# Finishing layer 0 by groups of four tiles inside the slot loop, with layer 1's normalisation and splits started early and h1 moved

A Trainium2 kernel in raw Bass, reviewed for correctness before it was run.

## The reference

~~~python
import numpy as np
import jax
import jax.numpy as jnp
def _softmax(x, axis=-1):
    return jax.nn.softmax(x, axis=axis)
def _gelu(x):
    return jax.nn.gelu(x, approximate=True)
def _silu(x):
    return jax.nn.silu(x)
def _sigmoid(x):
    return jax.nn.sigmoid(x)
def _layernorm(x, axis=-1, eps=1e-05):
    m = jnp.mean(x, axis=axis, keepdims=True)
    v = jnp.var(x, axis=axis, keepdims=True)
    return (x - m) / jnp.sqrt(v + eps)
def _scatter_add(tgt, idx, src, axis=0):
    return tgt.at[idx].add(src)
def _segment_sum(src, seg, n):
    return jax.ops.segment_sum(src, seg, n)
kernel_name = 'mk_adj_preln_d4_adj_r2_5a9217'
def setup_inputs(seed: int=0):
    np.random.seed(seed)
    _w = jnp.asarray
    def _rec_inputs():
        import jax
        import jax.numpy as jnp
        _gk = jax.random.key(seed)
        x = 0.0002141 + 1 * jax.random.normal(jax.random.fold_in(_gk, 1), (2048, 128), jnp.float32)
        _a = jax.random.bernoulli(jax.random.fold_in(_gk, 2), 0.000976562, (2048, 2048))
        _af = _a.astype(jnp.float32)
        adj = _af
        return (x, adj)
    x, adj = _rec_inputs()
    def _L0_gnn_setup():
        import jax, jax.numpy as jnp
        import numpy as np
        N = 3072
        IN_F = 128
        OUT_F = 128
        H = 4
        OUT_PER_HEAD = OUT_F // H
        ALPHA = 0.2
        NEG_BIG = -9000000000000000.0
        key = jax.random.key(seed)
        k1, k2, k3, k4 = jax.random.split(key, 4)
        h_mat = jax.random.normal(k1, (N, IN_F), dtype=jnp.float32)
        adj = (jax.random.uniform(k2, (N, N)) < 0.05).astype(jnp.float32)
        weight = jax.random.normal(k3, (IN_F, H * OUT_PER_HEAD), dtype=jnp.float32) * (1.0 / np.sqrt(IN_F))
        att_weight = jax.random.normal(k4, (H, 2 * OUT_PER_HEAD), dtype=jnp.float32) * (1.0 / np.sqrt(OUT_PER_HEAD))
        return {'h_mat': h_mat, 'adj': adj, 'weight': weight, 'att_weight': att_weight}
    _L0_gnn_all = _L0_gnn_setup()
    _L0_gnn_in = {k: v for k, v in _L0_gnn_all.items() if k in ('weight', 'att_weight')}
    del _L0_gnn_all
    def _L1_gnn_setup():
        import jax, jax.numpy as jnp
        import numpy as np
        N, E, D = (4096, 4096, 128)
        key = jax.random.key(seed)
        k1, k2 = jax.random.split(key)
        X = jax.random.normal(k1, (N, D), dtype=jnp.float32)
        H = jax.random.uniform(k2, (N, E), dtype=jnp.float32)
        return {'X': X, 'H': H}
    _L1_gnn_all = _L1_gnn_setup()
    _L1_gnn_in = {k: v for k, v in _L1_gnn_all.items() if k in ()}
    del _L1_gnn_all
    def _L2_gnn_setup():
        import jax, jax.numpy as jnp
        import numpy as np
        N, C_IN, C_OUT, K = (4096, 128, 128, 3)
        key = jax.random.key(seed)
        k1, k2, k3 = jax.random.split(key, 3)
        x = jax.random.normal(k1, (N, C_IN), dtype=jnp.float32)
        L = jax.random.normal(k2, (N, N), dtype=jnp.float32) / np.sqrt(N).astype(np.float32)
        W = jax.random.normal(k3, (K, C_OUT, C_IN), dtype=jnp.float32) / np.sqrt(C_IN).astype(np.float32)
        return {'x': x, 'L': L, 'W': W}
    _L2_gnn_all = _L2_gnn_setup()
    _L2_gnn_in = {k: v for k, v in _L2_gnn_all.items() if k in ('W',)}
    del _L2_gnn_all
    def _L3_gnn_setup():
        import jax, jax.numpy as jnp
        import numpy as np
        N_NODE = 2048
        N_FEA_IN = 128
        N_FEA_OUT = 128
        key = jax.random.key(seed)
        k_x, k_a, k_w, k_att = jax.random.split(key, 4)
        stdv_w = 1.0 / np.sqrt(N_FEA_OUT)
        stdv_a = 1.0 / np.sqrt(2 * N_FEA_OUT)
        X = jax.random.normal(k_x, (N_NODE, N_FEA_IN), dtype=jnp.float32)
        A = jax.random.uniform(k_a, (N_NODE, N_NODE), dtype=jnp.float32)
        W = jax.random.uniform(k_w, (N_FEA_IN, N_FEA_OUT), minval=-stdv_w, maxval=stdv_w, dtype=jnp.float32)
        a = jax.random.uniform(k_att, (1, 2 * N_FEA_OUT), minval=-stdv_a, maxval=stdv_a, dtype=jnp.float32)
        return {'X': X, 'A': A, 'W': W, 'a': a}
    _L3_gnn_all = _L3_gnn_setup()
    _L3_gnn_in = {k: v for k, v in _L3_gnn_all.items() if k in ('W', 'a')}
    del _L3_gnn_all
    return {'x': x, 'adj': adj, 'L0_gnn_weight': _L0_gnn_in['weight'], 'L0_gnn_att_weight': _L0_gnn_in['att_weight'], 'L2_gnn_W': _L2_gnn_in['W'], 'L3_gnn_W': _L3_gnn_in['W'], 'L3_gnn_a': _L3_gnn_in['a']}
def reference(x, adj, L0_gnn_weight, L0_gnn_att_weight, L2_gnn_W, L3_gnn_W, L3_gnn_a):
    import jax
    import jax.numpy as jnp
    def _L0_gnn_ref(h_mat, adj, weight, att_weight):
        import jax, jax.numpy as jnp
        import numpy as np
        N = 3072
        IN_F = 128
        OUT_F = 128
        H = 4
        OUT_PER_HEAD = OUT_F // H
        ALPHA = 0.2
        NEG_BIG = -9000000000000000.0
        n = h_mat.shape[0]
        wh = jnp.matmul(h_mat, weight).reshape(n, H, OUT_PER_HEAD)
        a_src = att_weight[:, :OUT_PER_HEAD]
        a_dst = att_weight[:, OUT_PER_HEAD:]
        logit_parent = jnp.einsum('nhf,hf->nh', wh, a_src)
        logit_child = jnp.einsum('nhf,hf->nh', wh, a_dst)
        e = jax.nn.leaky_relu(logit_parent[:, None, :] + logit_child[None, :, :], ALPHA)
        att = jnp.where(adj[..., None] > 0, e, NEG_BIG)
        att = jax.nn.softmax(att, axis=1)
        h_prime = jnp.einsum('njh,jhf->nhf', att, wh)
        return h_prime.reshape(n, -1)
    def _L1_gnn_ref(X, H):
        import jax, jax.numpy as jnp
        import numpy as np
        N, E, D = (4096, 4096, 128)
        msg = jnp.matmul(H.T, X)
        inv_deg = 1.0 / H.sum(axis=0)
        inv_deg = jnp.where(jnp.isinf(inv_deg), 0.0, inv_deg)
        return msg * inv_deg[:, None]
    def _L2_gnn_ref(x, L, W):
        import jax, jax.numpy as jnp
        import numpy as np
        N, C_IN, C_OUT, K = (4096, 128, 128, 3)
        k = W.shape[0]
        T0 = x
        T1 = L @ x
        out = T0 @ W[0].T
        if k > 1:
            out = out + T1 @ W[1].T
        for j in range(2, k):
            T2 = 2.0 * (L @ T1) - T0
            out = out + T2 @ W[j].T
            T0, T1 = (T1, T2)
        return out
    def _L3_gnn_ref(X, A, W, a):
        import jax, jax.numpy as jnp
        import numpy as np
        N_NODE = 2048
        N_FEA_IN = 128
        N_FEA_OUT = 128
        XW = jnp.matmul(X, W)
        f = W.shape[1]
        s_col = jnp.matmul(XW, a[0, :f])
        s_row = jnp.matmul(XW, a[0, f:])
        Z1 = jax.nn.leaky_relu(s_row[:, None] + s_col[None, :], negative_slope=0.01)
        den = jnp.exp(Z1)
        num = jnp.matmul(A, den)
        att = jnp.where(num != 0, den / jnp.where(num != 0, num, 1.0), 0.0)
        H = jnp.matmul(A, jnp.matmul(att, XW))
        return H
    h = jnp.maximum(_layernorm(x, axis=-1), 0.0)
    x = x + _L0_gnn_ref(h, adj, L0_gnn_weight, L0_gnn_att_weight)
    h = jnp.maximum(_layernorm(x, axis=-1), 0.0)
    x = x + _L1_gnn_ref(h, adj)
    h = jnp.maximum(_layernorm(x, axis=-1), 0.0)
    x = x + _L2_gnn_ref(h, adj, L2_gnn_W)
    h = jnp.maximum(_layernorm(x, axis=-1), 0.0)
    x = x + _L3_gnn_ref(h, adj, L3_gnn_W, L3_gnn_a)
    return x
_drawn_inputs = setup_inputs
def setup_inputs(seed=0):
    import zlib
    import numpy as np
    out = dict(_drawn_inputs(seed))
    spreads = {}
    factors = {'L0_gnn_att_weight': 3.122}
    for name, (base, spread) in spreads.items():
        noise = np.random.default_rng([zlib.crc32(name.encode()), seed]).standard_normal(out[name].shape)
        drawn = base * np.exp(spread * noise) if base else spread * noise
        out[name] = jnp.asarray(drawn.astype(out[name].dtype))
    for name, factor in factors.items():
        out[name] = (out[name] * factor).astype(out[name].dtype)
    return out
~~~

## The kernel before

This version passed the check below.

Parts that the change does not touch are left out, as marked.

~~~python
import math
import concourse.bass as bass
from concourse import mybir
from contextlib import ExitStack
F32 = mybir.dt.float32
F32R = mybir.dt.float32r
I32 = mybir.dt.int32
BF16 = mybir.dt.bfloat16
ALU = mybir.AluOpType
ACT = mybir.ActivationFunctionType
AX_X = mybir.AxisListType.X
P = 128
N = 2048
T = N // P
D = 128
H = 4
F = D // H
F1 = F + 1
HALF = N // 2
HT = T // 2
GT = 4
NG = T // GT
BANK = 512
PW = 3 * D + 2
PC = 3 * D + 1
WC = H * F1 + H
WP = D + 2 * H
PG = -(-T // 3)
CHUNKS = ((0, 6), (6, 13), (13, 16))
HP = P // 2
JW = CHUNKS[2][0]
NC = len(CHUNKS)
EPS = 1e-5
TAYLOR = 11
HALVINGS = 3
TINY = 1.2e-38
KB = 1024
LOW = 1.25
def gnn_stack(nc, x, adj, w0, att0, w2, w3, a3, out):
    ctx = ExitStack()
    with ctx:
        def at(name, kb, shape, dt=F32):
            return nc.alloc_sbuf_tensor_at(name, shape, dt, offset=int((kb + LOW) * KB))
        def sem(name):
            return ctx.enter_context(nc.semaphore(name))
        A = at("A", 0, [P, T, N], BF16)
        ATr = at("ATr", 0, [P, T, HALF], F32R)
        AT = at("AT", 64, [P, T, N], BF16)
        X = at("X", 128, [P, T, D])
        WX = at("WX", 136, [P, T, WC])
        WH = WX[:, :, 0:H * F1].rearrange("p t (h f) -> p t h f", f=F1)
        B = 144.5
# ... lines 53 to 71 left out
        O = at("O", B + 57, [P, T, H, F1])
# ... lines 73 to 75 left out
        G = [at(f"G_{b}", B + 4 * b, [P, T, P], BF16) for b in range(2)]
        zc = [at(f"zc_{b}", B + 8 + 6 * b, [P, NC, H, P]) for b in range(4)]
        wc = [at(f"wc_{b}", B + 32 + 1.75 * b, [P, NC, WC]) for b in range(4)]
        ATc = [at(f"ATc_{b}", B + 39 + 1.5 * b, [P, NC, P]) for b in range(2)]
        rows = [at(f"rows_{b}", B + 44 + 2 * b, [P, H * P]) for b in range(2)]
        tauT = at("tauT", B + 42.5, [T * H, P])
        tau = nc.dram_tensor("tau", (T * H, P), F32).ap()
        kept_G = nc.dram_tensor("kept_G", (T * P, T * P), BF16).ap()
        kept_A = nc.dram_tensor("kept_A", (T * P, NC * P), F32).ap()
        rest0 = at("rest0", B + 52, [P, 4, WC])
        vcol = at("vcol", B + 42, [P, T, H])
        tri = at("tri", B + 54.25, [P, P], BF16)
        some = at("some", B + 54.75, [P, T, T], BF16)
        whp = at("whp", B + 55.25, [P, T, 3, WC], BF16)
        Os = at("Os", B + 29, [P, T, H, F1])
        accs = [at(f"accs_{b}", B + 15.375 + 6.03125 * b, [P, GT, PC]) for b in range(2)]
        pcs2 = at("pcs2", 171.9375, [P, T, 2 * D], F32R)
        pcs = at("pcs", 187.9375, [P, T, PW], BF16)
        h1 = at("h1", 172, [P, T, D])
        h2 = [at(f"h2_{b}", 200 + 2 * b, [P, GT, D]) for b in range(2)]
        Ar = [at(f"Ar_{b}", 8 * b, [P, T, P], F32R) for b in range(4)]
        pcs1 = at("pcs1", 32, [P, T, 2 * D], F32R)
        ys = at("ys", 136, [P, T, 3 * D])
        sg = at("sg", B + 60, [P, GT, D])
        rest = at("rest", B + 62, [P, GT, D])
        hTs = [at(f"hTs_{b}", B + 64 + 2 * b, [P, BANK]) for b in range(2)]
        accs2 = [at(f"accs2_{b}", 48 + 4 * b, [P, GT, 2 * D]) for b in range(2)]
        hTs3 = [at(f"hTs3_{b}", 56 + 2 * b, [P, BANK]) for b in range(2)]
        h3 = [at(f"h3_{b}", 60 + 2 * b, [P, GT, D]) for b in range(2)]
        sg3 = at("sg3", 160, [P, GT, D])
        den_hi = [at(f"den_hi_{b}", 136 + 8 * b, [P, T, P], F32R) for b in range(2)]
# ... lines 107 to 116 left out
        XW = at("XW", 204, [P, T, D + 2])
        CR = XW[:, :, D:D + 2]
# ... lines 119 to 192 left out
        bank = [ctx.enter_context(nc.psum_tensor(f"bank{i}", [P, BANK], F32)) for i in range(8)]
# ... lines 194 to 307 left out
        CREDIT = {uv_free: 2, p_free: 2, oT_ready: 4, o_turned: 2, o_kept: 2, at_copied[0]: 2, at_copied[1]: 2, mm_copied: 2,
# ... lines 309 to 361 left out
        def _(sp):
# ... lines 363 to 374 left out
            def by_slots():
                for it in range(T):
                    if it >= 2:
                        sp.wait_ge(pc_ready, it + 3)
                    sp.dma_start(rows[it % 2][:, :], tau[H * it:H * it + H, :].rearrange("h p -> (h p)").partition_broadcast(P)
                                 ).then_inc(rows_loaded[it % 2], 16)
                    keep_one_hot(it)
                    if it > 0:
                        keep_adjacency(it - 1)
                keep_adjacency(T - 1)
                for b in range(2):
                    sp.wait_ge(g_kept[b], 16 * HT)
                    sp.wait_ge(a_kept[b], 16 * HT)
                sp.wait_ge(lone_ready, 1)
                sp.dma_start(kept_A.rearrange("(t p) c -> t p c", p=P)[:, P - 1, 0:P].rearrange("t i -> i t"), lone[:, :],
                             allow_slow_non_contiguous=True).then_inc(lone_kept, 16)
                sp.wait_ge(lone_kept, 16)
                sp.wait_ge(acc_used, 2 * NG + 2)
                fetch(0)
                fetch(1)
            def nothing_kept():
                for b in range(2):
                    sp.sem_inc(g3_loaded[b], 16)
                    sp.sem_inc(a3_loaded[b], 16)
            def keep_one_hot(it):
                sp.wait_ge(g_ready, 2 * it + 2)
                sp.dma_start(kept_G[P * it:P * it + P, :], G[it % 2][:, :, :].rearrange("p j s -> p (j s)")
                             ).then_inc(g_kept[it % 2], 16)
            def keep_adjacency(it):
                sp.wait_ge(e_copied, it + 3)
# ... lines 405 to 428 left out
        def _(pool):
# ... lines 430 to 442 left out
            def rstd_of(layer):
                for q in range(NG):
                    ts = slice(GT * q, GT * q + GT)
                    pool.wait_ge(var_ready, NG * layer + q + 1)
                    nc.gpsimd.tensor_tensor(rstd[:, ts], var[:, ts], power[:, ts], ALU.pow).then_inc(rstd_ready, 1)
            def diagonal(dst, col, n):
                if not isinstance(n, int) or n >= 2:
# ... lines 450 to 452 left out
                nc.gpsimd.tensor_tensor(dst[:, :].rearrange("p (t q) -> p t q", q=P),
                                        ident[:, :].unsqueeze(1).to_broadcast([P, 4, P]),
                                        col.unsqueeze(2).to_broadcast([P, 4, P]), ALU.mult).then_inc(diag_ready, 1)
            rstd_of(0)
            pool.wait_ge(logits_ready, 1)
# ... lines 458 to 506 left out
            def rstd_group(layer, q):
                ts = slice(GT * q, GT * q + GT)
                pool.wait_ge(var_ready, NG * layer + q + 1)
                nc.gpsimd.tensor_tensor(rstd[:, ts], var[:, ts], power[:, ts], ALU.pow).then_inc(rstd_ready, 1)
            def even_tile(t, done):
                pool.wait_ge(mm_bank, done)
# ... lines 513 to 527 left out
            def over_all3():
# ... lines 529 to 540 left out
                def z_step(jt, s=None):
                    for q in range(2):
# ... lines 543 to 546 left out
                        nc.gpsimd.tensor_tensor(zb[q][:, :, :],
                                                cB3[:, bass.ds(jt * P, P)].unsqueeze(1).to_broadcast([P, HT, P]),
                                                r3[:, HT * q:HT * q + HT].unsqueeze(2).to_broadcast([P, HT, P]),
                                                ALU.add).then_inc(z_ready, 1)
                def lo_step(s, jt, b):
                    for q in range(2):
                        pool.wait_ge(den_ready, 2 * s + q + 1)
                        qs = slice(HT * q, HT * q + HT)
                        nc.gpsimd.tensor_tensor(den_lo[b][:, qs, :], zb[q][:, :, :], den_hi[b][:, qs, :].bitcast(F32),
                                                ALU.subtract).then_inc(lo_ready, 1)
                    if isinstance(jt, int) and jt == T - 1:
                        if s == T - 1:
# ... lines 559 to 574 left out
        def _(act):
# ... lines 576 to 585 left out
            def second_half(it):
                act.wait_ge(at_bank[1], it + 1)
                nc.scalar.copy(AT[:, HT:T, P * it:P * it + P],
                               bankb[2 * (it % 2) + 1][:, :].rearrange("p (j i) -> p j i", j=HT)).then_inc(at_copied[1], 1)
            def turned(q):
                act.wait_ge(hT_banks, q + 1)
# ... lines 592 to 601 left out
            for it in range(4, T):
                second_half(it - 3)
                convert(it)
                if it == 9:
                    act.wait_ge(guard_ready, 1)
                    nc.scalar.activation(qcol[:, :, :], qcol[:, :, :], ACT.Exp, scale=-0.8).then_inc(exp0_ready, 1)
                    nc.scalar.activation(vcol[:, :, :], WX[:, :, H * F1:WC], ACT.Exp, scale=0.2).then_inc(exp0_ready, 1)
                    act.wait_ge(exp0_ready, 2)
                    nc.scalar.activation(WX[:, :, H * F1:WC], WX[:, :, H * F1:WC], ACT.Exp, scale=0.8).then_inc(exp0_ready, 1)
            for it in range(T - 3, T):
                second_half(it)
            def over_all():
# ... lines 614 to 617 left out
                with act.Fori(0, 2) as g:
                    for e in range(2):
                        for half in range(2):
# ... lines 621 to 625 left out
                                nc.scalar.copy((pmB, p2B)[k // 2][:, lo:lo + BANK], bank[4 + k % 2][:, :]).then_inc(bc_copied, 1)
                            act.wait_ge(bc_copied, 16 + 4 * u + 4)
                            act.wait_ge(cur_ready, 6 * g + 3 * e + 3)
                            hs = slice(HALF * half, HALF * half + HALF)
                            for jt in range(T):
                                act.wait_ge(uv_free, T * u + jt + 1)
                                nc.scalar.activation(ub[jt % 2][:, :], pmB[:, hs], ACT.Exp, bias=cc[e][:, jt:jt + 1]).then_inc(uv_ready, 1)
                                nc.scalar.activation(vb[jt % 2][:, :], p2B[:, hs], ACT.Exp, bias=cc2[e][:, jt:jt + 1]).then_inc(uv_ready, 1)
                            act.wait_ge(p_free, T * u + T + 2)
                            act.wait_ge(o_turned, u + 1)
                            nc.scalar.copy(oT[half][:, 0:BANK], bank[2 * half][0:F1, :])
                            nc.scalar.copy(oT[half][:, BANK:HALF], bank[2 * half + 1][0:F1, :]).then_inc(oT_ready, 1)
            def slot_copies(it, b):
                act.wait_ge(gathered, it + 3)
                act.wait_ge(pc_used, it + 1)
                nc.scalar.copy(wc[b][:, :, :].rearrange("p c w -> p (c w)"), bank[b % 2][:, 0:NC * WC]).then_inc(w_copied, 1)
                act.wait_ge(pc_ready, it + 3)
                if within(it, -2):
                    act.wait_ge(a_kept[b % 2], 8 * (it - b % 2))
                nc.scalar.copy(ATc[b % 2][:, :, :].rearrange("p c i -> p (c i)"),
                               bank[2 + b % 2][:, 0:NC * P]).then_inc(e_copied, 1)
            def copy_output(it):
                act.wait_ge(pc_used, it + 5)
                if not isinstance(it, int):
                    apart(act)
                nc.scalar.copy(Oc[:, bass.ds(it, 1), :, :].rearrange("p o h f -> p (o h f)"),
                               bank[7][:, 0:H * F1]).then_inc(oc_copied, 1)
            def previous_output(it, b):
                if not isinstance(it, int) or it > 0:
                    copy_output(it - 1)
            def by_slots():
                rounds(act, slot_copies, previous_output)
                copy_output(T - 1)
                for b in range(2):
                    act.wait_ge(g_kept[b], 16 * HT)
                    act.wait_ge(a_kept[b], 16 * HT)
                act.sem_inc(bc_copied, 48)
            choose(act, 0, by_slots, over_all)
            def products(dst, number, columns, turned=None, projected=None):
                for q in range(NG):
                    act.wait_ge(acc_used, NG * number + q + 1)
                    with act.Fori(0, GT // 2) as g:
                        for b in range(2):
                            act.wait_ge(mm_bank, T * number + GT * q + 2 * g + b + 1)
                            nc.scalar.copy(dst[q % 2][:, bass.ds(2 * g + b, 1), 0:columns].rearrange("p o n -> p (o n)"),
                                           bank[b][:, 0:columns]).then_inc(mm_copied, 1)
                    if turned is not None and q >= 1:
                        turned(q - 1)
                    if turned is not None and q >= 2:
# ... lines 675 to 712 left out
            def projected3(q):
                act.wait_ge(proj_banks, T + 2 * q + 1)
                nc.scalar.copy(XW[:, GT * q:GT * q + 3, :].rearrange("p t f -> p (t f)"), bank[4][:, 0:3 * (D + 2)])
                nc.scalar.copy(XW[:, GT * q + 3, :], bank[7][:, 0:D + 2]).then_inc(proj_ready, 1)
                act.wait_ge(proj_ready, T + q + 1)
                ts = slice(GT * q, GT * q + GT)
                nc.scalar.activation(q3[:, ts].unsqueeze(2), XW[:, ts, D:D + 1], ACT.Exp, scale=0.99).then_inc(q3_ready, 1)
                act.wait_ge(proj_banks, T + 2 * q + 2)
                js = slice(q * BANK, q * BANK + BANK)
                half, k = HP * (q % 2), BANK * (q // 2)
                nc.scalar.activation(qBw[half:half + HP, k:k + BANK], bank[5][half:half + HP, :], ACT.Exp, scale=0.99)
                nc.scalar.activation(qB3[:, js], bank[5][:, :], ACT.Exp, scale=0.99).then_inc(qt_ready, 1)
            for q in range(NG):
                act.wait_ge(shift_ready, q + 1)
                for t in range(GT * q, GT * q + GT):
                    last = nc.scalar.activation(h1[:, t, :], X[:, t, :], ACT.Relu, scale=rstd[:, t:t + 1],
                                                bias=var[:, t:t + 1])
                last.then_inc(h1_ready, 1)
            products(accs, 0, PC, turned_group(hTs, 1), projected2)
            wide_products(accs, 1)
            nc.scalar.preload_act_table_set("natural_log_exp_and_others")
            wide_products(accs2, 2, turned_group(hTs3, 2), projected3)
            for q in range(NG):
                act.wait_ge(bc_bank, 48 + q + 1)
                nc.scalar.copy(tB3[:, q * BANK:q * BANK + BANK], bank[6 - 4 * (q % 2)][:, :]).then_inc(bc_copied, 1)
            def broadcast_copies(n0):
                act.wait_ge(bc_copied, n0)
                for k in range(8):
                    act.wait_ge(bc_bank, n0 + k + 1)
                    nc.scalar.copy((cB3, rB3)[k // 4][:, (k % 4) * BANK:(k % 4 + 1) * BANK], bank[4 + k % 2][:, :]).then_inc(bc_copied, 1)
                act.wait_ge(bc_copied, n0 + 8)
            def over_all3():
# ... lines 745 to 748 left out
                def den_step(s, jt, b):
                    act.wait_ge(num_bank, 2 * s + 2)
                    for q in range(2):
# ... lines 752 to 754 left out
                        act.wait_ge(act_seq, 2 * s + q + 1)
                        nc.scalar.copy(den_hi[b][:, HT * q:HT * q + HT, :], z).then_inc(den_ready, 1)
                def dT_step(s, jt, b, half):
                    for c in range(2):
# ... lines 759 to 762 left out
                        nc.scalar.activation(dv[c][:, :], rB3[:, lo:lo + BANK], ACT.Exp, bias=c3s[:, bass.ds(jt, 1)],
                                             scale=0.01).then_inc(dT_ready, 1)
                    act.wait_ge(att_free, s + 1)
                    nc.scalar.copy(xwc[b][:, :], XW[:, bass.ds(jt, 1), 0:D].rearrange("p o f -> p (o f)")).then_inc(xw_cur, 1)
# ... lines 767 to 773 left out
            def inverse(it, b, c):
# ... lines 775 to 778 left out
                act.wait_ge(ln_ready, n + 1)
                nc.scalar.activation(yc[b][c][:, :], yc[b][c][:, :], ACT.Exp, scale=-1.0).then_inc(y_ready, 1)
            def keep3(it, b):
                act.wait_ge(att3_used, 4 * it + 12)
                if not isinstance(it, int):
                    apart(act)
                nc.scalar.activation(Un[:, bass.ds(it, 1), :].rearrange("p o f -> p (o f)"), bank[6 + b][:, 0:D], ACT.Copy,
                                     scale=um3[:, bass.ds(it, 1)]).then_inc(un3_kept, 1)
            def tile3(it, b):
                for c in range(4):
# ... lines 789 to 799 left out
        def _(pe):
# ... lines 801 to 820 left out
            def turn_h(q):
                pe.wait_ge(h_ready, q + 1)
                if q >= 2:
                    pe.wait_ge(hT_ready, q - 1)
# ... lines 825 to 930 left out
            def slot_output(it, b):
                pe.wait_ge(pc_ready, it + 5)
                pe.wait_ge(w_copied, it + 3)
                if not isinstance(it, int) or it > 0:
                    pe.wait_ge(oc_copied, it)
                for h in range(H):
                    for c in range(NC):
# ... lines 938 to 966 left out
            def wide_product(pieces, number, turn=None, project=None):
                pe.wait_ge(pieces_ready, NG * number + NG)
                for q in range(NG):
                    for k in range(GT):
                        t = GT * q + k
                        pe.wait_ge((ar_even, ar_odd)[t % 2], HT * (number - 1) + t // 2 + 1)
                        pe.wait_ge(mm_copied, T * number + t + 1)
                        for kt in range(T):
# ... lines 975 to 985 left out
            def turn_group(layer, use):
                def run(q):
                    pe.wait_ge(h_ready, NG * layer + q + 1)
                    if q >= 2:
                        pe.wait_ge(hT_ready, 4 * use + q - 1)
# ... lines 991 to 1127 left out
        def _(dve):
# ... lines 1129 to 1133 left out
            def counted(by_slots, over_all):
# ... lines 1135 to 1142 left out
                return lambda: run(by_slots), lambda: run(over_all)
            def group(q):
                return slice(GT * q, GT * q + GT)
            def moments(q):
                for t in range(GT * q, GT * q + GT):
                    last = nc.vector.bn_stats(stats[:, t, :], X[:, t, :])
# ... lines 1149 to 1152 left out
                nc.vector.tensor_scalar(var[:, group(q)], mv[:, group(q), 1:2].rearrange("p t o -> p (t o)"), EPS, None,
                                        ALU.add).then_inc(var_ready, 1)
            def normal(layer, q, dst):
                dve.wait_ge(rstd_ready, NG * layer + q + 1)
                for t in range(GT * q, GT * q + GT):
                    last = nc.vector.tensor_scalar(dst[:, t, :], X[:, t, :], mv[:, t, 0:1], rstd[:, t:t + 1],
# ... lines 1159 to 1161 left out
                dve.sem_inc(h_ready, 1)
            def split(src, dst, q, tmp):
                d = dst[:, group(q), :]
                then(nc.vector.tensor_copy(d[:, :, 0:D], src))
# ... lines 1166 to 1177 left out
            def normal_group(layer, use, q, ring):
                dve.wait_ge(rstd_ready, NG * layer + q + 1)
                dve.wait_ge(hT_banks, 4 * use + max(0, q - 1))
                h = ring[q % 2]
# ... lines 1182 to 1219 left out
            for k in range(2):
                then(nc.vector.tensor_tensor(a3B[:, k, :], a3B[:, k, :], W3[:, 0:D], ALU.mult))
                then(nc.vector.tensor_reduce(W3[:, D + k:D + k + 1], a3B[:, k, :], AX_X, ALU.add))
            nc.vector.tensor_copy(a3B[:, :, :], W3[:, D:D + 2].unsqueeze(2).to_broadcast([P, 2, D])).then_inc(w3_ready, 1)
            dve.wait_ge(x_loaded, 16)
            for q in range(NG):
# ... lines 1226 to 1230 left out
            then(nc.vector.tensor_copy(W2[:, :, :].rearrange("p k o -> p (k o)"), bank[4][:, 0:3 * D]))
            nc.vector.tensor_tensor(W2[:, 0, :], W2[:, 0, :], W2[:, 2, :], ALU.subtract).then_inc(w2_ready, 1)
            first_half(1)
            for g in range(3):
# ... lines 1235 to 1246 left out
            dve.wait_ge(wsum_bank, 1)
            nc.vector.tensor_copy(wsum[:, :, :].rearrange("p h f -> p (h f)"), bank[4][:, 0:H * F1]).then_inc(wsum_ready, 1)
            dve.wait_ge(ext_bank, 1)
            then(nc.vector.tensor_reduce(exm[:, :], bank[5][0:2 * H, 0:P], AX_X, ALU.max))
# ... lines 1251 to 1268 left out
            nc.vector.tensor_copy(iota[:, :], bank[5][:, 0:P]).then_inc(iota_ready, 1)
            dve.wait_ge(iota_ready, 1)
            dve.wait_ge(rank_bank, 2)
            then(nc.vector.tensor_tensor(slots[:, :, :], bank[4][:, 0:T * T].rearrange("p (i j) -> p i j", j=T),
                                         some[:, :, :], ALU.mult))
            then(nc.vector.tensor_reduce(over[:, :], slots[:, :, :].rearrange("p i j -> p (i j)"), AX_X, ALU.max))
            then(nc.vector.tensor_scalar(over[:, :], over[:, :], float(P - 1), None, ALU.is_gt))
            then(nc.vector.tensor_tensor(over[:, :], over[:, :], spread[:, H:H + 1], ALU.max))
            dve.sem_inc(over_ready, 1)
            nc.vector.tensor_copy(slotb[:, :, :], slots[:, :, :]).then_inc(choice, 1)
            dve.wait_ge(over_bank, 1)
            nc.vector.tensor_scalar(dense[:, :], bank[5][:, 0:1], 0.0, None, ALU.is_gt).then_inc(choice, 1)
            def finish(o):
                Ow, Osw = (t[:, :, :, :].rearrange("p t h f -> p t (h f)") for t in (o, Os))
                then(nc.vector.tensor_scalar(tcol[:, :, :].unsqueeze(3), o[:, :, :, F:F1], 0.0, None, ALU.is_equal))
                then(nc.vector.tensor_scalar(mk[:, :], tcol[:, :, 0:1].rearrange("p t o -> p (t o)"), 1.0, None,
                                             ALU.subtract))
                nc.vector.tensor_copy(lone[:, :], tcol[:, :, 0:1].rearrange("p t o -> p (t o)")).then_inc(lone_ready, 1)
                then(nc.vector.tensor_tensor(Os[:, :, :, :], tcol[:, :, :].unsqueeze(3).to_broadcast([P, T, H, F1]),
                                             wsum[:, :, :].unsqueeze(1).to_broadcast([P, T, H, F1]), ALU.mult))
                then(nc.vector.tensor_tensor(Ow, Ow, Osw, ALU.add))
                then(nc.vector.reciprocal(tcol[:, :, :].unsqueeze(3), o[:, :, :, F:F1]))
                then(nc.vector.tensor_tensor(o[:, :, :, 0:F], o[:, :, :, 0:F],
                                             tcol[:, :, :].unsqueeze(3).to_broadcast([P, T, H, F]), ALU.mult))
                X4 = X[:, :, :].rearrange("p t (h f) -> p t h f", h=H)
                then(nc.vector.tensor_tensor(X4, X4, o[:, :, :, 0:F], ALU.add))
            def over_all():
                dve.wait_ge(exp0_ready, 3)
                then(nc.vector.tensor_scalar(cmin[:, :], cmin[:, :], 1.0, None, ALU.subtract))
                for h in range(H):
                    dve.wait_ge(bc_copied, 4 * h + 4)
                    then(nc.vector.tensor_scalar(cB[h][:, :], cB[h][:, :], cmin[:, h:h + 1], None, ALU.subtract))
                for it in range(T):
                    for h in range(H):
                        then(nc.vector.tensor_tensor_reduce(out=junk[:, :], in0=A[:, it, :], in1=cB[h][:, :], scale=1.0,
                                                            scalar=0.0, op0=ALU.mult, op1=ALU.max,
                                                            accum_out=cmax[:, it, h:h + 1]))
                then(nc.vector.tensor_tensor(cmax[:, :, :], cmax[:, :, :],
                                             cmin[:, :].unsqueeze(1).to_broadcast([P, T, H]), ALU.add))
                leaky_sum(cmax[:, :, :])
                dve.wait_ge(pieces0_ready, 25)
                nc.vector.tensor_scalar(p2col[:, :, :].rearrange("p h t -> p t h"), pcol[:, :, :], 0.2, None,
                                        ALU.mult).then_inc(guard_ready, 1)
                nc.vector.tensor_tensor(pmcol[:, :, :].rearrange("p h t -> p t h"), pcol[:, :, :], mcol[:, :, :],
                                        ALU.subtract).then_inc(guard_ready, 1)
                nc.vector.tensor_scalar(c2col[:, :, :], c1col[:, :, :], 0.2, None, ALU.mult).then_inc(guard_ready, 1)
                dve.wait_ge(guard_ready, 4)
                nc.vector.tensor_tensor(p2col[:, :, :].rearrange("p h t -> p t h"),
                                        p2col[:, :, :].rearrange("p h t -> p t h"), mcol[:, :, :],
                                        ALU.subtract).then_inc(guard_ready, 1)
                for grp in range(2):
                    dve.wait_ge(at_copied[grp], T + 2)
                with dve.Fori(0, 2) as g:
                    for e in range(2):
                        for half in range(2):
                            u = 4 * g + 2 * e + half
                            for jt in range(T):
# ... lines 1326 to 1328 left out
                                nc.vector.tensor_tensor(ub[b][:, :], ub[b][:, :], vb[b][:, :], ALU.max).then_inc(pmax, 1)
                                dve.wait_ge(pmax, n + 1)
                                dve.wait_ge(p_free, n + 1)
                                nc.vector.tensor_tensor(pb[b][:, :], ub[b][:, :], AT[:, jt, HALF * half:HALF * half + HALF],
                                                        ALU.min).then_inc(p_ready, 1)
                                dve.wait_ge(p_ready, n + 1)
                                dve.sem_inc(uv_free, 1)
                            dve.wait_ge(o_turned, u + 3)
                            nc.vector.tensor_copy(O[:, HT * half:HT * half + HT, bass.ds(2 * g + e, 1), :].rearrange("p t o f -> p t (o f)"),
                                                  bank[6 + half][:, 0:HT * F1].rearrange("p (t f) -> p t f", f=F1)
                                                  ).then_inc(o_kept, 1)
                dve.wait_ge(o_kept, 8 + 2)
                finish(O)
            def one_hot(it, b):
                dve.wait_ge(gathered, it + 1)
                if it >= 2:
                    dve.wait_ge(g_kept[it % 2], 16 * (it // 2))
                nc.vector.tensor_tensor(G[b % 2][:, 0:JW, :], iota[:, :].unsqueeze(1).to_broadcast([P, JW, P]),
                                        slotb[:, it, 0:JW].unsqueeze(2).to_broadcast([P, JW, P]),
                                        ALU.is_equal).then_inc(g_ready, 1)
                nc.vector.tensor_tensor(G[b % 2][:, JW:T, :].rearrange("p j (h s) -> p j h s", h=2),
                                        iota[:, HP:P].unsqueeze(1).unsqueeze(1).to_broadcast([P, T - JW, 2, HP]),
                                        slotb[:, it, JW:T].unsqueeze(2).unsqueeze(3).to_broadcast([P, T - JW, 2, HP]),
                                        ALU.is_equal).then_inc(g_ready, 1)
            def slot_weights(it, b):
                dve.wait_ge(w_copied, it + 3)
# ... lines 1355 to 1357 left out
                for c in range(NC):
                    ps = slice(0 if c < NC - 1 else HP, P)
                    for h in range(H):
                        last = nc.vector.scalar_tensor_tensor(
                            zc[b][ps, c, h, :], rows[b % 2][ps, P * h:P * h + P],
                            wc[b][ps, c, H * F1 + h:H * F1 + h + 1], ATc[b % 2][ps, c, :], ALU.max, ALU.mult)
                last.then_inc(pc_ready, 1)
            def by_slots():
                for it in range(T):
                    if 0 < it < T - 1:
                        one_hot(it + 1, (it + 1) % 4)
                    slot_weights(it, it % 4)
                dve.wait_ge(oc_copied, T)
                for b in range(2):
                    dve.wait_ge(g_kept[b], 16 * HT)
                    dve.wait_ge(a_kept[b], 16 * HT)
                finish(Oc)
            dve.wait_ge(choice, 1)
            one_hot(0, 0)
            one_hot(1, 1)
            choose(dve, 0, *counted(by_slots, over_all))
            for q in range(NG):
                moments(q)
            then(nc.vector.memset(pcs[:, :, 3 * D:PW], 1.0))
            for q in range(NG):
                dve.wait_ge(rstd_ready, NG + q + 1)
                nc.vector.scalar_tensor_tensor(var[:, group(q)].unsqueeze(2), mv[:, group(q), 0:1], -1.0,
                                               rstd[:, group(q)].unsqueeze(2), ALU.mult, ALU.mult).then_inc(shift_ready, 1)
                dve.sem_inc(h_ready, 1)
            for q in range(NG):
                dve.wait_ge(h1_ready, q + 1)
                split(h1[:, group(q), :], pcs, q, rest)
            def layer1(q):
                dve.wait_ge(mm_copied, GT * q + GT + 2)
                gq = group(q)
                dg = accs[q % 2][:, :, 3 * D:PC].rearrange("p t o -> p (t o)")
                then(nc.vector.tensor_scalar(inv[:, gq], dg, 0.0, None, ALU.is_equal))
                then(nc.vector.tensor_tensor(deg[:, gq], dg, inv[:, gq], ALU.add))
                then(nc.vector.reciprocal(deg[:, gq], deg[:, gq]))
                then(nc.vector.tensor_scalar(inv[:, gq], dg, 0.0, None, ALU.not_equal))
                then(nc.vector.tensor_tensor(inv[:, gq], inv[:, gq], deg[:, gq], ALU.mult))
                join(accs, 0, q, sg)
                then(nc.vector.tensor_tensor(sg[:, :, :], sg[:, :, :], inv[:, gq].unsqueeze(2).to_broadcast([P, GT, D]),
                                             ALU.mult))
                then(nc.vector.tensor_tensor(X[:, gq, :], X[:, gq, :], sg[:, :, :], ALU.add))
# ... lines 1403 to 1426 left out
            nc.vector.tensor_copy(last3[:, :, 0:1], zeros[:, 0:NC].unsqueeze(2)).then_inc(rp_ready, 1)
            nc.vector.tensor_copy(last3[:, :, 1:2], ident[:, P - 1:P].to_broadcast([P, NC]).unsqueeze(2)).then_inc(rp_ready, 1)
            dve.wait_ge(rp_ready, 2)
            def scaled(q0, q1):
# ... lines 1431 to 1460 left out
            exponentials(NG - 1, NG)
            nc.vector.tensor_tensor(um3[:, :].unsqueeze(2), ul3[:, :, 0:1], mk[:, :].unsqueeze(2), ALU.mult).then_inc(rp_ready, 1)
            nc.vector.tensor_copy(rp[:, :, :, 0], ul3[:, :, :]).then_inc(rp_ready, 1)
            dve.wait_ge(rp_ready, 4)
            nc.vector.tensor_tensor(rest2[:, :, :], ul3[:, :, :], rp[:, :, :, 0], ALU.subtract).then_inc(rp_ready, 1)
            dve.wait_ge(rp_ready, 5)
            nc.vector.tensor_copy(rp[:, :, :, 1], rest2[:, :, :]).then_inc(rp_ready, 1)
            dve.wait_ge(rp_ready, 6)
            nc.vector.tensor_tensor(rest2[:, :, :], rest2[:, :, :], rp[:, :, :, 1], ALU.subtract).then_inc(rp_ready, 1)
            dve.wait_ge(rp_ready, 7)
            nc.vector.tensor_copy(rp[:, :, :, 2], rest2[:, :, :]).then_inc(rp_ready, 1)
            def over_all3():
# ... lines 1473 to 1481 left out
                def rec_step(s, jt, b, half):
                    dve.wait_ge(att_free, s + 2)
                    for c in range(2):
# ... lines 1485 to 1492 left out
                        dve.wait_ge(num_free, 2 * s + c + 5)
                        nc.vector.reciprocal(mx[c][:, :], mx[c][:, :]).then_inc(rec_ready, 1)
                def second_half():
                    dve.wait_ge(num_bank, 2 * T + 4)
# ... lines 1497 to 1501 left out
            def edges3(it, b):
# ... lines 1503 to 1505 left out
                if within(it, -2):
                    dve.wait_ge(denc_ready, 3 * it - 3)
                nc.vector.tensor_tensor(ul, last3[:, :, :].unsqueeze(3), pieces[:, :, :, 2:3], ALU.add).then_inc(rc_seq, 1)
                dve.wait_ge(rc_seq, 3 * it + 1)
                nc.vector.tensor_tensor(ul, ul, pieces[:, :, :, 1:2], ALU.add).then_inc(rc_seq, 1)
                dve.wait_ge(rc_seq, 3 * it + 2)
                nc.vector.tensor_tensor(ul, ul, pieces[:, :, :, 0:1], ALU.add).then_inc(rc_seq, 1)
                dve.wait_ge(rc_seq, 3 * it + 3)
                dve.sem_inc(e3_copied, 1)
# ... lines 1515 to 1520 left out
            def own3(it, b):
# ... lines 1522 to 1525 left out
                nc.vector.tensor_tensor(dTc[b][:, :, :],
                                        tB3[:, bass.ds(it * P, P)].unsqueeze(1).to_broadcast([P, T, P]),
                                        q3[:, :].unsqueeze(2).to_broadcast([P, T, P]), ALU.max).then_inc(own3_ready, 1)
            def times_y(it, b, c):
                n = 4 * it + c
# ... lines 1531 to 1538 left out
            def refine(it, b, c):
# ... lines 1540 to 1542 left out
                nc.vector.scalar_tensor_tensor(yc[b][c][:, :], tc[c % 2][:, :], 2.0,
                                               dTc[b][:, 4 * c:4 * c + 4, :].rearrange("p j i -> p (j i)"),
                                               ALU.subtract, ALU.mult).then_inc(att3_ready, 1)
            def tile3(it, b):
                for c in range(4):
# ... lines 1548 to 1577 left out
            for q in range(NG):
                dve.wait_ge(mm_copied, 3 * T + GT * q + GT + 2)
                join_wide(accs3, q, s3)
                nc.vector.tensor_tensor(X[:, group(q), :], X[:, group(q), :], s3[:, :, :], ALU.add).then_inc(x_final, 1)
                dve.wait_ge(x_final, q + 1)
_INS = ["x", "adj", "L0_gnn_weight", "L0_gnn_att_weight", "L2_gnn_W", "L3_gnn_W", "L3_gnn_a"]
def kernel(**inputs):
# ... lines 1585 to 1590 left out
    for name in _INS:
        a = np.ascontiguousarray(inputs[name])
        arrays[f"in_{name}"] = a
        args.append(nc.dram_tensor(f"in_{name}", a.shape, mb.dt.from_np(a.dtype), kind="ExternalInput").ap())
    args.append(nc.dram_tensor("out_0", (N, D), mb.dt.float32, kind="ExternalOutput").ap())
# ... lines 1596 to 1599 left out
~~~

## The change

The end of the attention layer used to run as one block after all 16 slot tiles, followed by the layer-norm statistics, the ReLU and the bf16 splits of layer 1. This version works in groups of four tiles. Groups 0 to 2 are normalised, added to `X` and given their moments while VectorE is still working on later slot tiles, and their ReLU and splits run before the last group is finished. The `Os` scratch tile is replaced by one fused multiply-add per tile, and `h1` moves onto the space of the one-hot tiles `G`, which are free by then.

~~~diff
--- before.py
+++ after.py
@@ -86,13 +86,12 @@
         vcol = at("vcol", B + 42, [P, T, H])
         tri = at("tri", B + 54.25, [P, P], BF16)
         some = at("some", B + 54.75, [P, T, T], BF16)
         whp = at("whp", B + 55.25, [P, T, 3, WC], BF16)
-        Os = at("Os", B + 29, [P, T, H, F1])
         accs = [at(f"accs_{b}", B + 15.375 + 6.03125 * b, [P, GT, PC]) for b in range(2)]
         pcs2 = at("pcs2", 171.9375, [P, T, 2 * D], F32R)
         pcs = at("pcs", 187.9375, [P, T, PW], BF16)
-        h1 = at("h1", 172, [P, T, D])
+        h1 = at("h1", B, [P, T, D])
         h2 = [at(f"h2_{b}", 200 + 2 * b, [P, GT, D]) for b in range(2)]
         Ar = [at(f"Ar_{b}", 8 * b, [P, T, P], F32R) for b in range(4)]
         pcs1 = at("pcs1", 32, [P, T, 2 * D], F32R)
         ys = at("ys", 136, [P, T, 3 * D])
@@ -384,9 +383,9 @@
                 keep_adjacency(T - 1)
                 for b in range(2):
                     sp.wait_ge(g_kept[b], 16 * HT)
                     sp.wait_ge(a_kept[b], 16 * HT)
-                sp.wait_ge(lone_ready, 1)
+                sp.wait_ge(lone_ready, NG)
                 sp.dma_start(kept_A.rearrange("(t p) c -> t p c", p=P)[:, P - 1, 0:P].rearrange("t i -> i t"), lone[:, :],
                              allow_slow_non_contiguous=True).then_inc(lone_kept, 16)
                 sp.wait_ge(lone_kept, 16)
                 sp.wait_ge(acc_used, 2 * NG + 2)
@@ -634,8 +633,16 @@
                             act.wait_ge(p_free, T * u + T + 2)
                             act.wait_ge(o_turned, u + 1)
                             nc.scalar.copy(oT[half][:, 0:BANK], bank[2 * half][0:F1, :])
                             nc.scalar.copy(oT[half][:, BANK:HALF], bank[2 * half + 1][0:F1, :]).then_inc(oT_ready, 1)
+                for q in range(NG - 1):
+                    relu(q)
+            def relu(q):
+                act.wait_ge(shift_ready, q + 1)
+                for t in range(GT * q, GT * q + GT):
+                    last = nc.scalar.activation(h1[:, t, :], X[:, t, :], ACT.Relu, scale=rstd[:, t:t + 1],
+                                                bias=var[:, t:t + 1])
+                last.then_inc(h1_ready, 1)
             def slot_copies(it, b):
                 act.wait_ge(gathered, it + 3)
                 act.wait_ge(pc_used, it + 1)
                 nc.scalar.copy(wc[b][:, :, :].rearrange("p c w -> p (c w)"), bank[b % 2][:, 0:NC * WC]).then_inc(w_copied, 1)
@@ -654,11 +661,14 @@
                 if not isinstance(it, int) or it > 0:
                     copy_output(it - 1)
             def by_slots():
                 rounds(act, slot_copies, previous_output)
+                for b in range(2):
+                    act.wait_ge(g_kept[b], 16 * HT)
+                for q in range(NG - 1):
+                    relu(q)
                 copy_output(T - 1)
                 for b in range(2):
-                    act.wait_ge(g_kept[b], 16 * HT)
                     act.wait_ge(a_kept[b], 16 * HT)
                 act.sem_inc(bc_copied, 48)
             choose(act, 0, by_slots, over_all)
             def products(dst, number, columns, turned=None, projected=None):
@@ -721,14 +731,9 @@
                 js = slice(q * BANK, q * BANK + BANK)
                 half, k = HP * (q % 2), BANK * (q // 2)
                 nc.scalar.activation(qBw[half:half + HP, k:k + BANK], bank[5][half:half + HP, :], ACT.Exp, scale=0.99)
                 nc.scalar.activation(qB3[:, js], bank[5][:, :], ACT.Exp, scale=0.99).then_inc(qt_ready, 1)
-            for q in range(NG):
-                act.wait_ge(shift_ready, q + 1)
-                for t in range(GT * q, GT * q + GT):
-                    last = nc.scalar.activation(h1[:, t, :], X[:, t, :], ACT.Relu, scale=rstd[:, t:t + 1],
-                                                bias=var[:, t:t + 1])
-                last.then_inc(h1_ready, 1)
+            relu(NG - 1)
             products(accs, 0, PC, turned_group(hTs, 1), projected2)
             wide_products(accs, 1)
             nc.scalar.preload_act_table_set("natural_log_exp_and_others")
             wide_products(accs2, 2, turned_group(hTs3, 2), projected3)
@@ -1277,22 +1282,37 @@
             dve.sem_inc(over_ready, 1)
             nc.vector.tensor_copy(slotb[:, :, :], slots[:, :, :]).then_inc(choice, 1)
             dve.wait_ge(over_bank, 1)
             nc.vector.tensor_scalar(dense[:, :], bank[5][:, 0:1], 0.0, None, ALU.is_gt).then_inc(choice, 1)
-            def finish(o):
-                Ow, Osw = (t[:, :, :, :].rearrange("p t h f -> p t (h f)") for t in (o, Os))
-                then(nc.vector.tensor_scalar(tcol[:, :, :].unsqueeze(3), o[:, :, :, F:F1], 0.0, None, ALU.is_equal))
-                then(nc.vector.tensor_scalar(mk[:, :], tcol[:, :, 0:1].rearrange("p t o -> p (t o)"), 1.0, None,
-                                             ALU.subtract))
-                nc.vector.tensor_copy(lone[:, :], tcol[:, :, 0:1].rearrange("p t o -> p (t o)")).then_inc(lone_ready, 1)
-                then(nc.vector.tensor_tensor(Os[:, :, :, :], tcol[:, :, :].unsqueeze(3).to_broadcast([P, T, H, F1]),
-                                             wsum[:, :, :].unsqueeze(1).to_broadcast([P, T, H, F1]), ALU.mult))
-                then(nc.vector.tensor_tensor(Ow, Ow, Osw, ALU.add))
-                then(nc.vector.reciprocal(tcol[:, :, :].unsqueeze(3), o[:, :, :, F:F1]))
-                then(nc.vector.tensor_tensor(o[:, :, :, 0:F], o[:, :, :, 0:F],
-                                             tcol[:, :, :].unsqueeze(3).to_broadcast([P, T, H, F]), ALU.mult))
-                X4 = X[:, :, :].rearrange("p t (h f) -> p t h f", h=H)
-                then(nc.vector.tensor_tensor(X4, X4, o[:, :, :, 0:F], ALU.add))
+            def finish(o, q):
+                gq = group(q)
+                flag = tcol[:, gq, 0:1].rearrange("p t o -> p (t o)")
+                then(nc.vector.tensor_scalar(tcol[:, gq, :].unsqueeze(3), o[:, gq, :, F:F1], 0.0, None, ALU.is_equal))
+                then(nc.vector.tensor_scalar(mk[:, gq], flag, 1.0, None, ALU.subtract))
+                nc.vector.tensor_copy(lone[:, gq], flag).then_inc(lone_ready, 1)
+                for t in range(GT * q, GT * q + GT):
+                    row = o[:, t, :, :].rearrange("p h f -> p (h f)")
+                    last = nc.vector.scalar_tensor_tensor(row, wsum[:, :, :].rearrange("p h f -> p (h f)"),
+                                                          tcol[:, t, 0:1], row, ALU.mult, ALU.add)
+                then(last)
+                dve.wait_ge(lone_ready, q + 1)
+                then(nc.vector.reciprocal(tcol[:, gq, :].unsqueeze(3), o[:, gq, :, F:F1]))
+                then(nc.vector.tensor_tensor(o[:, gq, :, 0:F], o[:, gq, :, 0:F],
+                                             tcol[:, gq, :].unsqueeze(3).to_broadcast([P, GT, H, F]), ALU.mult))
+            def added(o, q):
+                X4 = X[:, group(q), :].rearrange("p t (h f) -> p t h f", h=H)
+                then(nc.vector.tensor_tensor(X4, X4, o[:, group(q), :, 0:F], ALU.add))
+                moments(q)
+            def shift(q):
+                dve.wait_ge(rstd_ready, NG + q + 1)
+                nc.vector.scalar_tensor_tensor(var[:, group(q)].unsqueeze(2), mv[:, group(q), 0:1], -1.0,
+                                               rstd[:, group(q)].unsqueeze(2), ALU.mult, ALU.mult).then_inc(shift_ready, 1)
+                dve.sem_inc(h_ready, 1)
+            def first_splits():
+                then(nc.vector.memset(pcs[:, :, 3 * D:PW], 1.0))
+                for q in range(NG - 1):
+                    dve.wait_ge(h1_ready, q + 1)
+                    split(h1[:, group(q), :], pcs, q, rest)
             def over_all():
                 dve.wait_ge(exp0_ready, 3)
                 then(nc.vector.tensor_scalar(cmin[:, :], cmin[:, :], 1.0, None, ALU.subtract))
                 for h in range(H):
@@ -1337,9 +1357,14 @@
                             nc.vector.tensor_copy(O[:, HT * half:HT * half + HT, bass.ds(2 * g + e, 1), :].rearrange("p t o f -> p t (o f)"),
                                                   bank[6 + half][:, 0:HT * F1].rearrange("p (t f) -> p t f", f=F1)
                                                   ).then_inc(o_kept, 1)
                 dve.wait_ge(o_kept, 8 + 2)
-                finish(O)
+                for q in range(NG):
+                    finish(O, q)
+                    added(O, q)
+                for q in range(NG - 1):
+                    shift(q)
+                first_splits()
             def one_hot(it, b):
                 dve.wait_ge(gathered, it + 1)
                 if it >= 2:
                     dve.wait_ge(g_kept[it % 2], 16 * (it // 2))
@@ -1366,28 +1391,30 @@
                 for it in range(T):
                     if 0 < it < T - 1:
                         one_hot(it + 1, (it + 1) % 4)
                     slot_weights(it, it % 4)
-                dve.wait_ge(oc_copied, T)
+                    q = (it - 5) // GT
+                    if it >= 5 and it % GT == 1:
+                        dve.wait_ge(oc_copied, GT * q + GT)
+                        finish(Oc, q)
+                    if it >= 6 and it % GT == 2:
+                        added(Oc, (it - 6) // GT)
+                    if it >= 7 and it % GT == 3:
+                        shift((it - 7) // GT)
+                first_splits()
                 for b in range(2):
                     dve.wait_ge(g_kept[b], 16 * HT)
                     dve.wait_ge(a_kept[b], 16 * HT)
-                finish(Oc)
+                dve.wait_ge(oc_copied, T)
+                finish(Oc, NG - 1)
+                added(Oc, NG - 1)
             dve.wait_ge(choice, 1)
             one_hot(0, 0)
             one_hot(1, 1)
             choose(dve, 0, *counted(by_slots, over_all))
-            for q in range(NG):
-                moments(q)
-            then(nc.vector.memset(pcs[:, :, 3 * D:PW], 1.0))
-            for q in range(NG):
-                dve.wait_ge(rstd_ready, NG + q + 1)
-                nc.vector.scalar_tensor_tensor(var[:, group(q)].unsqueeze(2), mv[:, group(q), 0:1], -1.0,
-                                               rstd[:, group(q)].unsqueeze(2), ALU.mult, ALU.mult).then_inc(shift_ready, 1)
-                dve.sem_inc(h_ready, 1)
-            for q in range(NG):
-                dve.wait_ge(h1_ready, q + 1)
-                split(h1[:, group(q), :], pcs, q, rest)
+            shift(NG - 1)
+            dve.wait_ge(h1_ready, NG)
+            split(h1[:, group(NG - 1), :], pcs, NG - 1, rest)
             def layer1(q):
                 dve.wait_ge(mm_copied, GT * q + GT + 2)
                 gq = group(q)
                 dg = accs[q % 2][:, :, 3 * D:PC].rearrange("p t o -> p (t o)")
~~~

## The check

The check is the build for the chip, then a run in the instruction-level simulator with its race detector on. The run must end, and the outputs must be finite and agree with the reference within bounds. The ways it can end:

A. it passes
B. a data race: two accesses to the same memory (SBUF, PSUM or DRAM) that nothing orders, a PSUM bank conflict among them
C. a semaphore race: a wait that different increments can meet, or an increment or clear that is not ordered with a wait and can change what the wait sees
D. deadlock or hang: instructions wait on each other for ever, whether the build finds the cycle, the simulator stops, or the run times out
E. NaN or inf turns up in an output or on the way
F. wrong values: finite, but they differ from the reference by more than the check allows
G. a read of memory that was never written or still holds another tile's data, or an access out of bounds
H. the build refuses the kernel: no space, an operand or instruction that the hardware rules do not allow, or a check of the builder such as low-precision accumulation
I. the chip stops the program with an error

## The review, before the run

**h1 over G.** `h1` now occupies B to B+8, exactly `G[0]` and `G[1]`. ScalarE writes it in `relu`.
- PE's gathers read `G`. `slot_copies(15)` waits `gathered` for 18, which with the apparent credit of 2 is all 16 gathers.
- The stores to `kept_G` read `G`. ScalarE waits `g_kept[b]` for `16 * HT` on both parities before the first `relu`.
- `ys` (136 to 160) covers `h1` later. Layer 1 contracts over all nodes, so its products need all four splits before any projection can reach `ys`. Safe.

**pcs and rest written early.** `pcs` spans B+43.44 to B+55.5, over `rows`, `rest0`, `tri`, `some` and the first 0.25 KB of `whp`. `rest` (B+62) also lies in `whp`.
- `first_splits` follows `slot_weights(15)`. That waited `w_copied` for 18, which is after the last gather, so `whp` is dead.
- `rows` is read only by VectorE, earlier in its own queue.
- `ATc` (B+39 to B+42), still being stored, is not touched. The `a_kept` wait stays ahead of later users.
- `Oc` is live in this phase and its address is not shown. It is written while `whp` and `rows` are live, and the dead `WX` range fits its 8.25 KB.

**Loop counts.**
- `finish` runs at it = 5, 9, 13 with `oc_copied` 4, 8, 12.
- `added` runs at 6, 10, 14 and `shift` at 7, 11, 15. Each gives q = 0, 1, 2.
- `copy_output(3)` comes in ScalarE's round 4, right after `slot_copies(5)`, which `slot_weights(5)` already needed. No cycle.
- ScalarE's `relu(2)` needs `shift(2)`, issued at it = 15. VectorE asks for `oc_copied` T only after `first_splits`, so delaying `copy_output(15)` behind the ReLUs cannot lock.
- `g_kept` completes without help from ScalarE beyond its rounds.

**Semaphores in both branches.** Each branch gives `var_ready` 4, `lone_ready` 4, `shift_ready` 3, `h_ready` 3, `h1_ready` 3 and `pieces_ready` 3. The fourth of the last four comes after `choose`. Each has one incrementing engine. SP now waits `lone_ready` for NG, so the whole of `lone` is written before its DMA.

**finish.**
- The fused step computes `wsum * tcol + row`, as `Os` did.
- It uses head 0's flag for every head. A node without neighbours has a zero denominator in all four heads, and `mk` and `lone` already used head 0.
- `reciprocal` overwrites `tcol` only after `then(last)` and the `lone_ready` wait. Every dependent pair is joined by `then`. The Trainium skill's VectorE page says an unguarded same-engine read-after-write is unsafe, and none is left here.
- Slices are [P,4], [P,4,4,1] and [P,132]. All match.

**Concurrent access.** VectorE edits `Oc` group q while ScalarE fills later tiles, which are disjoint bytes. `X`, `var` and `rstd` are split by group in the same way.

**PE starting layer 1 early.** If PE starts on three groups of pieces, it writes bank 0. `slot_output(15)` waited `w_copied` 18, so ScalarE's reads of banks 0 and 1 are over. `copy_output(15)` reads bank 7.

**Dense path.** All four `finish`/`added` calls precede the splits, so `rest` over `O` is safe.

**Least trust.** Three things rest on lines left out.
- GpSimd must reach layer 1's `rstd` while the slot loop runs, since `shift(0)` at it = 7 waits `rstd_ready` 5. A wait on the end of that loop in GpSimd's slot branch would deadlock. In the old order it needed only `var_ready` there.
- `wsum` and `tcol` must lie outside `pcs`, because `finish(Oc, 3)` now follows `first_splits`.
- `counted` must absorb the larger number of `then` steps in both branches.

Nothing shown contradicts any of the three.

Chances: A 67%, B 9%, C 2%, D 8%, E 1%, F 6%, G 2%, H 4%, I 1%.

Forecast: A

## The result

The version failed with a data race.

~~~text
RaceCondition: Single-core race (core 0)
WRITE(pcs_114) without proper synchronization with prior op READ(rows_1_104) which is DVE instruction #416, but this WRITE is only synchronized with DVE instructions through #411.
Prior Instruction I-10361 : DVE TensorScalarPtr out=[dt.float32@zc_3_96_set+512:[[1536, 128], [1, 128]]] in=[dt.float32@rows_1_104_set:[[512, 128], [1, 128]], dt.float32@wc_3_100_set+268:[[408, 128], [1, 1]], dt.float32@ATc_1_102_set+128:[[384, 128], [1, 128]]] op0=AluOpType.max reverse0=False op1=AluOpType.mult reverse1=False apply_transpose=False is_tensor_scalar_addr=False is_scalar_tensor_tensor=True is_tensor_tensor_scan=False negate_second_output=False 
Current Instruction I-10372 : DVE Memset out=[dt.bfloat16@pcs_114_set+384:[[6176, 128], [386, 16], [1, 2]]] mode=Const constant=16256  update:S[vec]++1
~~~

## The repair

A later version passed the same check. Against the failing version:

~~~diff
--- before.py
+++ after.py
@@ -652,26 +652,27 @@
                 nc.scalar.copy(ATc[b % 2][:, :, :].rearrange("p c i -> p (c i)"),
                                bank[2 + b % 2][:, 0:NC * P]).then_inc(e_copied, 1)
             def copy_output(it):
                 act.wait_ge(pc_used, it + 5)
                 if not isinstance(it, int):
                     apart(act)
                 nc.scalar.copy(Oc[:, bass.ds(it, 1), :, :].rearrange("p o h f -> p (o h f)"),
                                bank[7][:, 0:H * F1]).then_inc(oc_copied, 1)
             def previous_output(it, b):
+                if isinstance(it, int) and it == T - 1:
+                    for k in range(2):
+                        act.wait_ge(g_kept[k], 16 * HT)
+                    for q in range(NG - 1):
+                        relu(q)
                 if not isinstance(it, int) or it > 0:
                     copy_output(it - 1)
             def by_slots():
                 rounds(act, slot_copies, previous_output)
-                for b in range(2):
-                    act.wait_ge(g_kept[b], 16 * HT)
-                for q in range(NG - 1):
-                    relu(q)
                 copy_output(T - 1)
                 for b in range(2):
                     act.wait_ge(a_kept[b], 16 * HT)
                 act.sem_inc(bc_copied, 48)
             choose(act, 0, by_slots, over_all)
             def products(dst, number, columns, turned=None, projected=None):
                 for q in range(NG):
                     act.wait_ge(acc_used, NG * number + q + 1)
                     with act.Fori(0, GT // 2) as g:
@@ -1394,18 +1395,19 @@
                     slot_weights(it, it % 4)
                     q = (it - 5) // GT
                     if it >= 5 and it % GT == 1:
                         dve.wait_ge(oc_copied, GT * q + GT)
                         finish(Oc, q)
                     if it >= 6 and it % GT == 2:
                         added(Oc, (it - 6) // GT)
                     if it >= 7 and it % GT == 3:
                         shift((it - 7) // GT)
+                dve.wait_ge(pc_ready, T + 4)
                 first_splits()
                 for b in range(2):
                     dve.wait_ge(g_kept[b], 16 * HT)
                     dve.wait_ge(a_kept[b], 16 * HT)
                 dve.wait_ge(oc_copied, T)
                 finish(Oc, NG - 1)
                 added(Oc, NG - 1)
             dve.wait_ge(choice, 1)
             one_hot(0, 0)
~~~

## Which parts matter

Each of these was run through the same check:

- only the part of the repair at lines 661 to 661 (from `if not isinstance(it, int) or it > 0:`) of the failing version: failed with a data race, as before
- only the part of the repair at lines 665 to 668 (from `for b in range(2):`) of the failing version: failed with a data race, as before
- only the part of the repair at lines 1403 to 1403 (from `first_splits()`) of the failing version: passed the check

## Why

**The fault.** The tool names a write by the `pcs` memset that opens `first_splits`: `then(nc.vector.memset(pcs[:, :, 3 * D:PW], 1.0))`. The printed offset 384 is 3·D, the width is 2, and constant 16256 is 0x3F80, which is bf16 1.0. The earlier read is a `scalar_tensor_tensor` of `slot_weights`. Offsets 512, 268 (136 + 132) and 128 give c = 1, h = 0.

**The overlap.** `rows_1` lies at B+46 KB, that is bytes 47104 to 49152 from B. `pcs` starts at byte 44480 from B. For tile t the memset writes 4 bytes at 45248 + 772·t. At t = 3 that is 47564, inside the h = 0 columns of `rows_1` (47104 to 47616).

**The missing order.** VectorE's code order at the end of the loop is:

1. Trip 14: `slot_weights(14)`, then `added(Oc, 2)`, whose `moments(2)` ends in the `var_ready` increment.
2. Trip 15: the 12 multiplies of `slot_weights(15)`, the last one incrementing `pc_ready`, then `shift(2)`.
3. `first_splits()`, beginning with the memset.

`shift(2)` waits `rstd_ready` for 7. GpSimd raises that only after `var_ready` 7, so VectorE is ordered behind the end of `moments(2)`. If that is #411, the multiplies of trip 15 are #412 to #423, and c = 1, h = 0 is the fifth, #416. Both printed numbers fit. The same wait covers `slot_weights(14)`, so the memset's writes into `rows_0` are ordered.

Nothing makes VectorE wait for its own `pc_ready` of trip 15. Before the change, `dve.wait_ge(oc_copied, T)` came first. It did so indirectly: `copy_output(15)` waits `pc_used` 20, and PE's `slot_output(15)`, which presumably raises `pc_used` (that line is left out), waits `pc_ready` 20. The change moved that wait, and with it the last `finish` and its `then` calls, behind `first_splits()` and put nothing in their place.

**The repair.** The line that counts is `dve.wait_ge(pc_ready, T + 4)` before `first_splits()`. Twenty is the value PE asks for at trip 15. It is a real ordering edge on completion of the last multiply, so it cures the race and does not merely hide it. It cannot block for ever, because the increment stands earlier in the same queue. Alone, it passed the check.

The ScalarE parts have nothing to do with this fault. They move the `g_kept` waits and `relu(0)` to `relu(2)` into the last round, before `copy_output(14)`. Each of them alone failed with the same kind of race.

**Not settled.** The #411 count assumes that the lines left out of `slot_weights` issue no VectorE compute instruction. The evidence does not show why the detector names c = 1 when c = 0, h = 0 reads the same bytes. Moving the `oc_copied` wait back ahead of `first_splits` should also order the pair, at the cost of the early start (not run).

## On a chip

Harm on a chip looks unlikely, though nothing shown measures it. Both accesses are on VectorE, which the Trainium skill's PSUM page calls a strict FIFO, and seven more multiplies and `shift(2)` stand between the named read and the overwriting memset. The nearest reader is the last multiply (c = 2, h = 3), whose columns the memset reaches at t = 5 (byte 49108); there only `shift(2)` stands between. The stale results in the skill's VectorE page are read-after-write between neighbouring instructions, whereas this is write-after-read, so the checker's objection may be the only effect.

## The review in hindsight

The review found the overlap and then dismissed it: "`rows` is read only by VectorE, earlier in its own queue." It took queue order on one engine as enough, without asking which wait would give that order. Yet a few paragraphs later it applied the semaphore rule to the same engine inside `finish`, where it noted the `then` calls and the `lone_ready` wait, which itself guards a write-after-read on `tcol`.

Two places in the code would have shown the gap. `slot_weights` ends in `last.then_inc(pc_ready, 1)`, which is no `then`, and no VectorE line shown before the repair waits on `pc_ready`. The diff takes `dve.wait_ge(oc_copied, T)` from ahead of the `pcs` memset and puts it behind. Following that wait back through `pc_used` and `pc_ready` shows that it ordered trip 15's reads before the memset.

The three places the review trusted least (GpSimd's order, the addresses of `wsum` and `tcol`, and `counted`) were not the cause.

## What to carry to other kernels

When a write is moved earlier onto reused memory, list every earlier reader and writer of those bytes, those on the same engine included, and name the wait, explicit drain or other ordering edge that orders each one. Here the check did not count VectorE's program order as one. When a change moves a wait down, follow its chain through the other engines to see which older instructions it also covered, and restore an edge for anything that now runs ahead of it.
